# A change to a kernel

A Trainium2 kernel in raw Bass. Each change is traced through the code before it is run; then its result is given, and at the end why.

## The kernel

This version passes the check below. Parts that the changes do not touch are left out, as marked.

~~~python
from contextlib import ExitStack
import concourse.bass as bass
from concourse import mybir
F32 = mybir.dt.float32
BF16 = mybir.dt.bfloat16
F16 = mybir.dt.float16
I32 = mybir.dt.int32
ALU = mybir.AluOpType
ACT = mybir.ActivationFunctionType
AX_X = mybir.AxisListType.X
PE, DVE = mybir.EngineType.PE, mybir.EngineType.DVE
ds = bass.ds
# ... lines 13 to 17 left out
DW = D + 2
HE = H * DW
NB = -(-N // P)
NPAD = NB * P
TAIL = N - (NB - 1) * P
EC = 125
COLS = E // EC
CU = 8
# ... lines 26 to 34 left out
GS = 2
GROUPS = -(-((E + N + NB * (GS * P - 1)) // (GS * P)) // 16) * 16
# ... lines 37 to 39 left out
CROW = CT + 1
CR = H * CROW
# ... lines 42 to 62 left out
def later(g, n=1):
    return not isinstance(g, int) or g >= n
def reused(j):
    return later(j)
def snapped(eng, value):
    return value if isinstance(value, int) else eng.snap(value)
def pipeline(eng, groups, stages, unroll=2, number=False):
    ahead, behind = max(lead for lead, _ in stages), min(lead for lead, _ in stages)
    def at(turn, s):
        numbers = {}
        for lead, fn in stages:
            q = s + lead
            if isinstance(turn, int) and not 0 <= unroll * turn + q < groups:
                continue
            if not number:
                fn(turn + q // unroll, q % unroll)
                continue
            if q not in numbers:
                numbers[q] = snapped(eng, unroll * turn + q)
            fn(turn + q // unroll, q % unroll, numbers[q])
    first = -(-(unroll - behind) // unroll)
    last = (groups - ahead) // unroll
    for t in range(-ahead, unroll * first):
        at(t // unroll, t % unroll)
    with eng.Fori(first, last) as i:
        for s in range(unroll):
            at(i, s)
    for t in range(unroll * last, groups - behind):
        at(t // unroll, t % unroll)
class Carver:
    def __init__(self, area):
        self.area, self.at = area, 0
    def __call__(self, words, dtype=F32, parts=P):
        assert self.at + words <= self.area.shape[1], (self.at, words, self.area.shape)
        v = self.area[0:parts, self.at:self.at + words]
        self.at += words
        return v if dtype == F32 else v.bitcast(dtype)
class Core:
    def __init__(self, nc, ctx):
# ... lines 102 to 115 left out
        self.valid = sb("valid", [P, NB], F32)
        self.ident = sb("ident", [P, P], F32)
# ... lines 118 to 128 left out
        self.psum = ctx.enter_context(nc.psum_tensor("bank", [P, 8 * 512], F32))
        self.bank = [self.psum[:, i * 512:(i + 1) * 512] for i in range(8)]
        def dram(name, shape, dt):
            return nc.dram_tensor(name, shape, dt, kind="Internal").ap()
        self.rec_d = dram("rec_by_dst", [SLOTS, 2], I32)
        self.lo_edge = dram("lo_edge", [COLS * P], F16)
        self.lo_slot = dram("lo_slot", [SLOTS], BF16)
        self.lo_slot_src = dram("lo_slot_src", [T_SRC * P], BF16)
        self.block_d = dram("block_d", [TILES], I32)
        self.block_s = dram("block_s", [TILES], I32)
        self.xl = dram("xl_table", [NPAD, HE], F32)
        self.kv = dram("kv_table", [NPAD, KV], F32)
        self.gates = dram("gates", [TILES, 4 * P], F32)
        self.rowgates = dram("rowgates", [2, TILES], F32)
        self.passing = []
    def sem(self, name):
        s = self.nc.alloc_semaphore(name)
        self.passing.append(s)
        return s
    def gather_sem(self, name):
        return self.ctx.enter_context(self.nc.semaphore(name))
    def recycle(self):
        with self.nc.Block() as block:
            @block.sync
            def _(sp):
                for s in self.passing:
                    sp.sem_clear(s)
        for s in self.passing:
            self.nc.release_semaphore(s)
        self.passing = []
def constants(k, io, by_src):
    nc = k.nc
    cut = Carver(k.node)
    row_i, part_i, tile_i = cut(P, I32), cut(1, I32), cut(TG, I32)
    fill_d = cut(2 * SLOTROW, I32)
    node_f, long_i = cut(NB), cut(T_SRC, I32)
    made, filled, order, stored = k.sem("c_iota"), k.sem("c_fill"), k.sem("c_order"), k.sem("c_stored")
    with nc.Block() as block:
        @block.gpsimd
        def _(pool):
            nc.gpsimd.iota(row_i, pattern=[[1, P]], base=0, channel_multiplier=0).then_inc(made, 1)
            nc.gpsimd.iota(part_i, pattern=[[1, 1]], base=0, channel_multiplier=1).then_inc(made, 1)
            nc.gpsimd.iota(tile_i, pattern=[[1, TG]], base=0, channel_multiplier=TG).then_inc(made, 1)
            nc.gpsimd.iota(k.node_i[:, :], pattern=[[P, NB]], base=0, channel_multiplier=1).then_inc(made, 1)
            nc.gpsimd.iota(long_i, pattern=[[1, T_SRC]], base=0, channel_multiplier=0).then_inc(made, 1)
        @block.vector
        def _(dve):
            do = Order(dve, order)
            do(nc.vector.memset(fill_d, 0))
            nc.vector.memset(fill_d.rearrange("p (s f) -> p s f", f=2)[:, :, 1:2], PAD_KEY).then_inc(filled, 1)
            dve.wait_ge(made, 5)
            do(nc.vector.tensor_copy(k.iota_f[:, :], row_i))
            do(nc.vector.tensor_copy(k.iota_b[:, :], row_i))
            do(nc.vector.tensor_copy(by_src.iota, long_i[0:EC, :]))
            do(nc.vector.tensor_copy(k.part_f[:, :], part_i))
            do(nc.vector.tensor_copy(k.tile_f[:, :], tile_i))
            do(nc.vector.tensor_copy(node_f, k.node_i[:, :]))
            do(nc.vector.tensor_scalar(k.valid[:, :], node_f, float(N), None, ALU.is_lt))
            do(nc.vector.tensor_scalar(k.ident[:, :], k.iota_f[:, :], k.part_f[:, 0:1], None, ALU.is_equal))
            do(nc.vector.tensor_scalar(k.upper[:, :], k.iota_f[:, :], k.part_f[:, 0:1], None, ALU.is_gt))
            do(nc.vector.tensor_scalar(k.lower[:, :], k.iota_f[:, :], k.part_f[:, 0:1], None, ALU.is_lt))
            do(nc.vector.memset(k.ones[:, :], 1.0))
        @block.sync
        def _(sp):
            sp.wait_ge(filled, 1)
            sp.dma_start(k.rec_d.rearrange("(p s) f -> p (s f)", p=P), fill_d).then_inc(stored, 16)
            sp.wait_ge(stored, 16)
def sort_by_dst(k, io, beside):
    nc = k.nc
    cut = Carver(k.node)
    HALF = CU // 2
    raw = {"src": cut(CU * EC, I32, RROWS), "dst": cut(CU * EC, I32, RROWS)}
    rows = {"src": cut(CU * EC, F32, RROWS), "dst": cut(CU * EC, F32, RROWS)}
    lo_i = cut(CU * EC, I32, RROWS)
    lo_b = cut(CU * P // 2, F16, RROWS)
    key = {"src": cut(COLS, F32, EC), "dst": cut(COLS, F32, EC)}
# ... lines 205 to 212 stand in the diff
    self_rec = far(2 * NB, I32).rearrange("p (b f) -> p b f", f=2)
    blk_f, blk_i = cut(TG), cut(TG, I32)
    junk = cut(NB)
    W = HALF * NB
    oh_lo = [cut(HALF * P // 2, BF16).rearrange("p (u m) -> p u m", u=HALF) for _ in range(2)]
    oh_hi = [cut(W // 2, BF16, EC) for _ in range(2)]
    hi3 = [v.rearrange("p (u m) -> p u m", u=HALF) for v in oh_hi]
    lo_bc = [cut(HALF * P, F16) for _ in range(HALF)]
    oh_loT = [cut(HALF * P // 2, F16) for _ in range(4)]
    coarse, fine = [cut(W // 2, F16) for _ in range(2)], [cut(W // 2, F16) for _ in range(2)]
    earlier = [cut(HALF * P // 2, BF16) for _ in range(2)]
    prod = [cut(W, F32, EC) for _ in range(2)]
    eye, off = cut(P // 2, F16), cut(HALF * P // 2, F16)
    one_row, middle_row = cut(P // 2, F16, 1), cut(W // 2, F16, 1)
    records = Records(k, beside.pay)
    pos_d = records.pos
    def one_hot_rows(out, part, col, width):
        shape = [EC, HALF, width]
        return nc.vector.tensor_tensor(out, k.iota_b[0:EC, 0:width].unsqueeze(1).to_broadcast(shape),
                                       part[:, ds(col, HALF)].unsqueeze(2).to_broadcast(shape), ALU.is_equal)
    loaded, order, lo_ready = k.sem("k_loaded"), k.sem("k_order"), k.sem("k_lo_ready")
    rows_ready, turned, stored, keys_done = k.sem("k_rows"), k.sem("k_turned"), k.sem("k_stored"), k.sem("k_copied")
    with nc.Block() as block:
        @block.sync
        def _(sp):
            for name in ("dst", "src"):
                sp.dma_start(raw[name], io[name].rearrange("(r e) -> r e", r=RROWS)).then_inc(loaded, 16)
            sp.wait_ge(lo_ready, 1)
            sp.dma_start(k.lo_edge.rearrange("(r e) -> r e", r=RROWS), lo_b).then_inc(stored, 16)
            sp.wait_ge(stored, 16)
        @block.vector
        def _(dve):
            do = Order(dve, order)
            dve.wait_ge(loaded, 32)
            nc.vector.tensor_copy(rows["dst"], raw["dst"]).then_inc(rows_ready, 1)
            nc.vector.tensor_copy(rows["src"], raw["src"]).then_inc(rows_ready, 1)
            do(nc.vector.memset(lo_b, float(2 * P)))
            do(nc.vector.tensor_scalar(lo_i, raw["dst"], P - 1, None, ALU.bitwise_and))
            nc.vector.tensor_copy(lo_b.rearrange("p (c e) -> p c e", e=P)[:, :, 0:EC],
                                  lo_i.rearrange("p (c e) -> p c e", e=EC)).then_inc(lo_ready, 1)
            for n, name in enumerate(("dst", "src")):
                for half in range(2):
                    dve.wait_ge(turned, 2 * n + half + 1)
                    dst = key[name].rearrange("p (r g) -> p g r", g=CU)[:, 4 * half:4 * half + 4, :]
                    do(nc.vector.tensor_copy(dst, k.bank[2 * n + half][0:EC, 0:4 * RROWS].rearrange("p (g r) -> p g r", g=4)))
            do(nc.vector.tensor_copy(beside.pay[:, :, 0], key["src"]))
            do(nc.vector.tensor_copy(beside.pay[:, :, 1], key["dst"]))
            do(nc.vector.tensor_copy(key_i, key["dst"]))
            do(nc.vector.tensor_scalar(part_i, key_i, P - 1, None, ALU.bitwise_and))
            do(nc.vector.tensor_copy(lo, part_i))
            do(nc.vector.tensor_scalar(part_i, key_i, 7, None, ALU.logical_shift_right))
            do(nc.vector.tensor_copy(hi, part_i))
            beside.key_blocks(do, key["src"])
        @block.tensor
        def _(pe):
            for n, name in enumerate(("dst", "src")):
                pe.wait_ge(rows_ready, n + 1)
                for half in range(2):
                    for g in range(4):
                        c = (4 * half + g) * EC
                        last = nc.tensor.transpose(k.bank[2 * n + half][0:EC, g * RROWS:(g + 1) * RROWS],
                                                   rows[name][:, c:c + EC], k.ident[0:RROWS, 0:RROWS])
# ... lines 275 to 288 stand in the diff
                    dve.wait_ge(oh_free[s], HU // 2 * i + n // 2 + 1)
                    c = HU * HALF * i + n * HALF
                    one_hot_rows(oh_lo[s][0:EC], lo, c, P)
                    one_hot_rows(hi3[s], hi, c, NB).then_inc(oh_ready[s], 1)
        @block.scalar
        def _(act):
            beside.count(act)
# ... lines 296 to 302 stand in the diff
                for n in range(HU):
# ... lines 304 to 310 stand in the diff
    blk_ready, stored, scattered = k.sem("t_blk"), k.sem("t_stored"), k.gather_sem("t_scat")
    with nc.Block() as block:
# ... lines 313 to 322 stand in the diff
                                       ALU.add))
            do(nc.vector.memset(one_row, 1.0))
            do(nc.vector.memset(middle_row, float(MIDDLE)))
            dve.wait_ge(summed, 1)
            block_tiles(k, do, k.bank[1][:, 0:NB], tot_i, tiles_f, tend, tbase, blk_f, blk_i, junk, GS)
            nc.vector.tensor_copy(blk_i, blk_f).then_inc(blk_ready, 1)
            do(nc.vector.scalar_tensor_tensor(out=start, in0=tbase, scalar=float(P), in1=k.bank[2][:, 0:NB],
                                              op0=ALU.mult, op1=ALU.add))
# ... lines 331 to 340 stand in the diff
        @block.tensor
        def _(pe):
            pe.wait_ge(cnt_ready, 1)
            nc.tensor.matmul(k.bank[1][:, 0:NB], k.ones[:, :], cnt, start=True, stop=True)
            nc.tensor.matmul(k.bank[2][:, 0:NB], k.upper[:, :], cnt, start=True, stop=True).then_inc(summed, 1)
        @block.sync
        def _(sp):
            sp.wait_ge(blk_ready, 1)
            sp.dma_start(k.block_d.rearrange("(p g) -> p g", p=P), blk_i).then_inc(stored, 16)
            sp.wait_ge(stored, 16)
    bc_ready = [k.sem(f"r_bc{s}") for s in range(HALF)]
    names = ("init", "coarse", "fine", "onehotT", "onehot", "flipped", "lo_rows", "matched", "earlier", "updated", "looked",
# ... lines 353 to 359 stand in the diff
    move_on_vector, move_on_scalar, move_on_tensor, move_on_sync = beside.permute()
    norm_on_sync, norm_on_scalar, norm_on_tensor, norm_on_vector, wait_features = norm_parts(
        k, k.feat[:, -2 * COLS - 4 * P:-2 * COLS], k.y2, k.node[:, 0:NPAD], k.node[:, NPAD:2 * NPAD], io["x"], "0")
    table_on_sync, table_on_scalar, table_on_tensor, table_on_vector = table_parts(*layer_tables(k, io, 1))
    sorted_src = k.sem("r_sorted")
    R = CU
    with nc.Block() as block:
        @block.sync
        def _(sp):
            def load_keys(j, s):
                if s % 2:
                    return
                h = R * j + s
                if reused(j):
                    sp.wait_ge(ohT_ready, h - R + 2)
                sp.dma_start(lo_bc[s // 2], k.lo_edge[ds(h * (HALF * P), 2 * HALF * P)].partition_broadcast(P)
                             ).then_inc(bc_ready[s // 2], 16)
            pipeline(sp, halves, [(0, load_keys)], R)
            beside.on_sync(sp)
            move_on_sync(sp)
            sp.sem_inc(sorted_src, 1)
            norm_on_sync(sp)
            table_on_sync(sp)
        @block.scalar
# ... lines 384 to 396 stand in the diff
                if later(h, 2):
                    act.wait_ge(updated, h - 1)
                nc.scalar.copy(oh_lo[s % 2].rearrange("p u m -> p (u m)"), flip[s % 2]).then_inc(lo_set, 1)
            def mark_earlier(j, s):
                h = R * j + s
                act.wait_ge(matched, h + 1)
# ... lines 403 to 409 stand in the diff
            wait_features(act)
# ... lines 411 to 417 stand in the diff
                if later(h, 2):
                    pe.wait_ge(lo_set, h - 1)
                for u in range(HALF):
                    last = nc.tensor.matmul(flip[s % 2][:, u * P:(u + 1) * P], oh_loT[s % 4][:, u * P:(u + 1) * P], eye,
                                            start=True, stop=True)
                last.then_inc(flipped, 1)
            def match_keys(j, s):
# ... lines 425 to 446 stand in the diff
                h = R * j + s
                if later(h, 2):
                    pe.wait_ge(multiplied, h - 1)
                nc.tensor.matmul(look[s % 2], one_row, middle_row, start=True, stop=True)
                for u in range(HALF):
                    for part in (coarse, fine):
                        nc.tensor.matmul(look[s % 2][:, u * NB:(u + 1) * NB], oh_loT[s % 4][:, u * P:(u + 1) * P],
                                         part[s % 2][:, u * NB:(u + 1) * NB], start=False, stop=True, skip_group_check=True)
            def count_earlier(j, s):
                h = R * j + s
                pe.wait_ge(earlier_set, h + 1)
                for u in range(HALF):
# ... lines 459 to 465 stand in the diff
            table_on_tensor(pe)
        @block.vector
        def _(dve):
            def high_rows(j, s):
                h = R * j + s
                if later(h, 2):
                    dve.wait_ge(looked, h - 1)
                    dve.wait_ge(multiplied, h - 1)
                one_hot_rows(hi3[s % 2], hi, snapped(dve, HALF * h), NB).then_inc(hi_set, 1)
            def key_columns(j, s):
                h = R * j + s
                if later(h, 4):
                    dve.wait_ge(looked, h - 3)
                dve.wait_ge(bc_ready[s // 2], 16 * j + 16)
                part = lo_bc[s // 2][:, s % 2 * HALF * P:(s % 2 + 1) * HALF * P]
                nc.vector.tensor_scalar(oh_loT[s % 4], part, k.part_f[:, 0:1], None, ALU.is_equal).then_inc(ohT_ready, 1)
            def split_table(j, s):
                h = R * j + s
# ... lines 484 to 490 stand in the diff
                if later(h, 2):
                    dve.wait_ge(ranked, h - 1)
                nc.vector.tensor_tensor(prod[s % 2], look[s % 2][0:EC, :], oh_hi[s % 2], ALU.mult).then_inc(multiplied, 1)
            def slots(j, s):
                h = R * j + s
                dve.wait_ge(multiplied, h + 1)
# ... lines 497 to 503 stand in the diff
            norm_on_vector(dve)
            table_on_vector(dve)
        @block.gpsimd
        def _(pool):
            for b in range(NB):
                n = P if b < NB - 1 else TAIL
                pool.indirect_dma_start(k.rec_d, bass.IndirectOffsetOnAxis(ap=self_pos[0:n, b:b + 1], axis=0),
                                        self_rec[0:n, b, :], None).then_inc(scattered, 16)
            records.write(pool, ranked)
            pool.wait_ge(scattered, 16 * NB)
class Records:
    def __init__(self, k, pay):
        self.k, self.pay = k, pay
        self.pos = k.gather_col[0:EC, 0:COLS]
        self.written = [k.gather_sem(f"r_written{s}") for s in range(DEEP)]
    def write(self, pool, ranked):
        k = self.k
        for c in range(COLS):
            n, turn = c % DEEP, c // DEEP
            if c % 4 == 0:
                pool.wait_ge(ranked, c // 4 + 1)
                pool.nop(nofuse=True)
            if turn:
                pool.wait_ge(self.written[n], 16 * turn)
                pool.nop(nofuse=True)
            pool.indirect_dma_start(k.rec_d, bass.IndirectOffsetOnAxis(ap=self.pos[:, c:c + 1], axis=0),
                                    self.pay[:, c, :], None).then_inc(self.written[n], 16)
        for n in range(DEEP):
            pool.wait_ge(self.written[n], 16 * (COLS // DEEP))
def block_tiles(k, do, total, tot_i, tiles_f, tend, tbase, blk_f, blk_i, junk, whole=1):
    nc = k.nc
    do(nc.vector.tensor_scalar(tot_i, total, float(whole * P - 1), None, ALU.add))
    do(nc.vector.tensor_scalar(tot_i, tot_i, 6 + whole, None, ALU.logical_shift_right))
    do(nc.vector.tensor_copy(tiles_f, tot_i))
    if whole > 1:
        do(nc.vector.tensor_scalar(tiles_f, tiles_f, float(whole), None, ALU.mult))
    do(nc.vector.tensor_tensor_scan(tend, k.ones[:, 0:NB], tiles_f, 0.0, ALU.mult, ALU.add))
    do(nc.vector.tensor_tensor(tbase, tend, tiles_f, ALU.subtract))
    for g in range(TG):
        do(nc.vector.tensor_scalar(junk, tend, k.tile_f[:, g:g + 1], None, ALU.is_le, ALU.add,
                                   accum_out=blk_f[:, g:g + 1]))
    do(nc.vector.tensor_scalar(blk_f, blk_f, float(NB - 1), None, ALU.min))
class SortBySrc:
    def __init__(self, k):
        self.k = k
        cut = Carver(k.feat)
        self.key_i, self.hi = cut(COLS, I32, EC), cut(COLS, F32, EC)
        self.away = [cut(COLS, F32, EC) for _ in range(2)]
        self.oh = [cut(COLS, F32, EC) for _ in range(2)]
        self.rank = cut(COLS, F32, EC)
        self.term = [cut(COLS, F32, EC) for _ in range(2)]
        self.lane, self.first = cut(NB, F32, EC), cut(NB, F32, EC)
        self.tot_i, self.tiles_f, self.tend, self.tbase = cut(NB, I32), cut(NB), cut(NB), cut(NB)
        self.blk_f, self.blk_i, self.junk = cut(TG), cut(TG, I32), cut(NB)
        self.pay = k.feat[0:EC, -2 * COLS:].bitcast(I32).rearrange("p (c f) -> p c f", f=2)
        self.iota = cut(T_SRC // 2, F16, EC)
        self.pos_i, self.part_i, self.dst_i = cut(COLS, I32, EC), cut(COLS, I32, EC), cut(COLS, I32, EC)
        self.lane_f, self.tile_f = cut(COLS, F32, EC), cut(COLS, F32, EC)
        self.piece = [cut(COLS, F32, EC) for _ in range(2)]
        self.to_tile = [cut(T_SRC // 2, F16, EC) for _ in range(MOVE)]
        self.to_lane = [cut(P, F16, EC) for _ in range(MOVE)]
        self.at_lane = [cut(P // 2, F16, EC) for _ in range(MOVE)]
        names = ("order", "away", "counted", "summed", "blk", "stored", "based", "oh", "term", "kept")
        (self.order, self.away_ready, self.counted, self.summed, self.blk_ready, self.stored, self.based, self.oh_ready,
         self.term_ready, self.kept) = (k.sem(f"s_{n}") for n in names)
        self.halves = [slice(0, COLS // 2), slice(COLS // 2, COLS)]
        self.total = [k.bank[0][0:EC, 0:COLS // 2], k.bank[1][0:EC, 0:COLS // 2]]
    def key_blocks(self, do, src_key):
        nc = self.k.nc
        do(nc.vector.tensor_copy(self.key_i, src_key))
        do(nc.vector.tensor_scalar(self.key_i, self.key_i, 7, None, ALU.logical_shift_right))
        do(nc.vector.tensor_copy(self.hi, self.key_i))
    def one_hot(self, act, n, b, out, **sums):
        nc, k, away = self.k.nc, self.k, self.away[n % 2]
        nc.scalar.activation(away, self.hi, ACT.Abs, scale=-1.0, bias=k.iota_f[0:EC, b:b + 1]).then_inc(self.away_ready, 1)
# ... lines 579 to 593 left out
    def on_vector(self, dve):
        k, nc, rank = self.k, self.k.nc, self.rank
        do = Order(dve, self.order)
        dve.wait_ge(self.summed, 1)
        block_tiles(k, do, k.bank[2][:, 0:NB], self.tot_i, self.tiles_f, self.tend, self.tbase, self.blk_f, self.blk_i,
                    self.junk)
        nc.vector.tensor_copy(self.blk_i, self.blk_f).then_inc(self.blk_ready, 1)
        do(nc.vector.scalar_tensor_tensor(out=self.first, in0=self.tbase[0:EC, :], scalar=float(P),
                                          in1=k.bank[2][0:EC, NB:2 * NB], op0=ALU.mult, op1=ALU.add))
# ... lines 603 to 612 left out
        for half, total in zip(self.halves, self.total):
            do(nc.vector.tensor_copy(self.pos_i[:, half], total))
    def on_tensor(self, pe):
# ... lines 616 to 620 left out
        for b in range(NB):
            pe.wait_ge(self.term_ready, b + 1)
            for half, total in zip(self.halves, self.total):
                last = nc.tensor.matmul(total, k.ident[0:EC, 0:EC], self.term[b % 2][:, half], start=b == 0, stop=True,
# ... lines 625 to 631 left out
    def permute(self):
# ... lines 633 to 635 left out
        cut = Carver(k.node)
        zero = cut(half // 2, F16, EC)
        low_f, high_f, both = cut(T_SRC), cut(T_SRC), cut(T_SRC, I32)
# ... lines 639 to 643 left out
        def on_vector(dve):
# ... lines 645 to 658 left out
            def shape(j, s, c):
                if later(c, MOVE):
# ... lines 661 to 666 left out
            pipeline(dve, COLS, [(0, shape)], MOVE, True)
# ... lines 668 to 690 left out
        def on_tensor(pe):
# ... lines 692 to 704 left out
            pipeline(pe, COLS, [(0, move)], MOVE, True)
            pe.wait_ge(lo_set, 1)
            for n in range(len(rows)):
                t = min(P, T_SRC - n * P)
                last = nc.tensor.transpose(k.bank[4 + n // 4][0:t, n % 4 * P:(n % 4 + 1) * P],
                                           k.lo_src[:, n * P:n * P + t], k.ident[:, :])
                if n % 4 == 3 or n == len(rows) - 1:
                    last.then_inc(turned, 1)
        def on_scalar(act):
            def scale(j, s, c):
                act.wait_ge(lane_set, c + 1)
                if later(c, MOVE):
# ... lines 717 to 721 left out
            pipeline(act, COLS, [(0, scale)], MOVE, True)
# ... lines 723 to 731 left out
def slot_tables(k, rec, block_dram, gathered, key, tag):
    nc = k.nc
    cut = Carver(k.wide)
# ... lines 735 to 744 left out
    of_group, moves, stay, at = cut(GROUPS, F32, 1), cut(GROUPS, F32, 1), cut(GROUPS, F32, 1), cut(GROUPS, F32, 1)
# ... lines 746 to 750 left out
    with nc.Block() as block:
# ... lines 752 to 768 left out
        def _(dve):
# ... lines 770 to 785 left out
            do(nc.vector.tensor_scalar(at, of_group, float(-NB), float(HE), ALU.add, ALU.mult))
            do(nc.vector.tensor_tensor(at, at, moves, ALU.mult))
            do(nc.vector.tensor_scalar(k.into_col[:, :], at, float(SPARE), None, ALU.add))
# ... lines 789 to 822 left out
        def _(pe):
            pe.wait_ge(rows_ready, 1)
            for n, rows in enumerate((node_f, lo_f)):
                for half, (g0, g1) in enumerate(((0, 4), (4, TG))):
                    for g in range(g0, g1):
                        last = nc.tensor.transpose(k.bank[2 * n + half][:, (g - g0) * P:(g - g0 + 1) * P],
                                                   rows[:, g * P:(g + 1) * P], k.ident[:, :])
# ... lines 830 to 848 left out
def center(k, do, dve, x, xc, square, mean, rstd, eps, sq_ready, squared, var_ready, rooted):
# ... lines 850 to 852 left out
    do(nc.vector.tensor_reduce(mean, x3, AX_X, ALU.add))
    do(nc.vector.tensor_scalar(mean, mean, 1.0 / D, None, ALU.mult))
    nc.vector.tensor_tensor(xc3, x3, mean.unsqueeze(2).to_broadcast([P, NB, D]), ALU.subtract).then_inc(sq_ready, 1)
    dve.wait_ge(squared, 1)
    do(nc.vector.tensor_reduce(rstd, square.rearrange("p (b d) -> p b d", d=D), AX_X, ALU.add))
# ... lines 858 to 863 left out
def norm_parts(k, work, x, rows, scratch, load, tag):
    nc = k.nc
    cut = Carver(work)
# ... lines 867 to 877 left out
    def on_scalar(act):
# ... lines 879 to 887 left out
        pipeline(act, NB, [(0, relu)])
    def on_tensor(pe):
        def turn(j, s):
# ... lines 891 to 893 left out
            nc.tensor.transpose(k.bank[s][:, 0:P], stage[s], k.ident[:, :]).then_inc(turned[s], 1)
        pipeline(pe, NB, [(0, turn)])
    def on_vector(dve):
        do = Order(dve, order)
# ... lines 898 to 905 left out
        pipeline(dve, NB, [(0, keep)])
# ... lines 907 to 912 left out
    on_sync, on_scalar, on_tensor, on_vector, _ = norm_parts(k, k.work, x, rows, scratch, load, tag)
# ... lines 914 to 920 left out
def table_parts(k, gathered_w, local_ws, gather_w, local_w, table, local, bias_rows, att, tag):
    nc = k.nc
    cut = Carver(k.work)
# ... lines 924 to 933 left out
    def on_sync(sp):
        for at, group in ((0, gathered_w), (gather_w, local_ws)):
            for v in group:
                if att is None:
                    sp.dma_start(w[:, at:at + v.shape[1]], v).then_inc(loaded, 16)
                else:
                    sp.dma_start(by_head(w[:, at:at + HE])[:, :, 0:D], v.rearrange("p (h d) -> p h d", h=H)
                                 ).then_inc(loaded, 16)
                at += v.shape[1]
# ... lines 943 to 950 left out
        pipeline(sp, NB, [(0, store)])
        for s in range(2):
            sp.wait_ge(stored[s], 16 * ((NB + 1 - s) // 2))
    def on_tensor(pe):
# ... lines 955 to 963 left out
        pipeline(pe, NB, [(0, products)])
    def on_scalar(act):
        def take(j, s):
            if reused(j):
                act.wait_ge(done[s], j)
            nc.scalar.copy(stage[s], k.hT[:, ds((2 * j + s) * P, P)]).then_inc(staged[s], 1)
        def copy(j, s):
            act.wait_ge(done[s], j + 1)
            if reused(j):
                act.wait_ge(stored[s], 16 * j)
            nc.scalar.copy(out[s], k.bank[s][:, 0:gather_w]).then_inc(copied[s], 1)
        pipeline(act, NB, [(1, take), (0, copy)])
    def on_vector(dve):
        do = Order(dve, order)
# ... lines 978 to 981 left out
        if att is not None:
            by_att = out[0][:, 0:HD].rearrange("p (h d) -> p h d", h=H)
            for v in (by_head(w[:, 0:HE]), by_head(w[:, HE:2 * HE]), by_head(bias[0])):
                do(nc.vector.tensor_tensor(by_att, v[:, :, 0:D], att_bc.rearrange("p (h d) -> p h d", h=H), ALU.mult))
                do(nc.vector.tensor_reduce(v[:, :, D], by_att, AX_X, ALU.add))
# ... lines 987 to 995 left out
        pipeline(dve, NB, [(0, keep)])
# ... lines 997 to 1004 left out
def gat_edges(k, att, tag):
    nc = k.nc
    groups, U = GROUPS, 2 * CG
    V = 4
    W = GS * HE
    cut = Carver(k.wide)
    ring = cut(U * W)
    ring4 = ring.rearrange("p (t h w) -> p t h w", h=H, w=DW)
    z = [cut(W) for _ in range(V)]
# ... lines 1014 to 1036 left out
    names = ("loaded", "order", "preset", "picked", "looked", "added", "weighed", "reduced", "placed", "weighted",
             "byvec", "summed", "acced", "fixed")
    (loaded, order, preset, picked, looked, added, weighed, reduced, placed, weighted, byvec, summed, acced,
# ... lines 1040 to 1046 left out
    with nc.Block() as block:
        @block.gpsimd
        def _(pool):
            def gather(j, s):
# ... lines 1051 to 1055 left out
                for u in range(GS):
                    at = s * W + u * HE
                    n = s % CG * GS + u
                    pool.indirect_dma_start(ring[:, at:at + HE], None, k.xl,
                                            bass.IndirectOffsetOnAxis(ap=index[s // CG][:, n:n + 1], axis=0)
                                            ).then_inc(gathered[s], 16)
            pipeline(pool, groups, [(0, gather)], U)
        @block.sync
        def _(sp):
# ... lines 1065 to 1075 left out
            def load_keys(j, s):
# ... lines 1077 to 1079 left out
                if later(g, 4):
# ... lines 1081 to 1084 left out
            def load_gates(j, s):
# ... lines 1086 to 1091 left out
                for h in range(H):
                    sp.dma_start(gate[n][h * CROW:h * CROW + CT, :], k.gates[ds(chunk(j, s) * CT, CT), :]
                                 ).then_inc(gate_set[n], 16)
                    for d in range(2):
                        at = d * CR + h * CROW + 1 - d
                        sp.dma_start(rowgate[n][0:1, at:at + CT], k.rowgates[d:d + 1, ds(chunk(j, s) * CT, CT)]
                                     ).then_inc(gate_set[n], 16)
            pipeline(sp, groups, [(12, load_index), (8, load_keys), (0, load_gates)], U)
        @block.tensor
        def _(pe):
            def look(j, s):
# ... lines 1103 to 1105 left out
                if later(g, 2):
# ... lines 1107 to 1114 left out
                last.then_inc(looked, 1)
            def sums(j, s):
# ... lines 1117 to 1120 left out
                if later(g, 2):
                    pe.wait_ge(acced, g - 1)
                for u in range(GS):
                    at = s * W + u * HE
                    last = nc.tensor.matmul(sums_in[s % 2], place[s % 2][:, u * P:(u + 1) * P], ring[:, at:at + HE],
                                            start=u == 0, stop=u == GS - 1)
                last.then_inc(summed, 1)
            def turn(j, s):
# ... lines 1129 to 1132 left out
                if later(c):
                    pe.wait_ge(shifted, c)
                pe.nop(nofuse=True)
                nc.tensor.transpose(rows_in, score[s // CG], k.ident[:, :]).then_inc(turned, 1)
            def turn_ends(j, s):
# ... lines 1138 to 1141 left out
                nc.tensor.transpose(ends_in[0], fwd[:, P - 1:P], k.ident[0:CR, 0:CR])
                nc.tensor.transpose(ends_in[1], bwd[:, 0:1], k.ident[0:CR, 0:CR]).then_inc(endsT, 1)
            def turn_carry(j, s):
# ... lines 1145 to 1148 left out
                nc.tensor.transpose(init_in[0], cfwd[:, 0:CR], k.ident[0:1, 0:1])
                nc.tensor.transpose(init_in[1], cbwd[:, 1:CR + 1], k.ident[0:1, 0:1]).then_inc(carryT, 1)
            def turn_back(j, s):
# ... lines 1152 to 1155 left out
                if later(c):
                    pe.wait_ge(weights, c)
                pe.nop(nofuse=True)
                nc.tensor.transpose(cols_in, ex, k.ident[0:CR, 0:CR])
                nc.tensor.matmul(fade_in, k.ones[0:1, :], fade, start=True, stop=True).then_inc(back, 1)
            pipeline(pe, groups, [(-2, turn), (2, look), (-2, turn_ends), (-12, sums), (-2, turn_carry), (-3, turn_back)], U)
        @block.scalar
        def _(act):
            def exps(j, s):
# ... lines 1165 to 1169 left out
                if later(c):
# ... lines 1171 to 1180 left out
            def reduce(j, s):
# ... lines 1182 to 1184 left out
                if s % CG == 0:
                    if later(c, 2):
# ... lines 1187 to 1189 left out
                for u in range(GS):
                    for h in range(H):
                        at = z[s % V][:, u * HE + h * DW:u * HE + (h + 1) * DW]
                        to = h * CROW + s % CG * GS + u
                        last = nc.scalar.activation(at, at, ACT.Copy, accum_out=score[s // CG][:, to:to + 1])
                last.then_inc(reduced, 1)
            pipeline(act, groups, [(-3, exps), (-11, weight), (0, reduce)], U)
        @block.vector
        def _(dve):
# ... lines 1199 to 1213 left out
            def picks(j, s):
# ... lines 1215 to 1218 left out
                if later(g, 4):
                    dve.wait_ge(looked, g - 2)
# ... lines 1221 to 1227 left out
            def add(j, s):
                g = U * j + s
                dve.wait_ge(gathered[s], 16 * GS * j + 16 * GS)
                dve.wait_ge(looked, g + 1)
                if later(g, V):
                    dve.wait_ge(reduced, g - V + 1)
                nc.vector.tensor_tensor(z[s % V].rearrange("p (u e) -> p u e", u=GS), pair[s % 2][:, :, 0:HE],
                                        ring[:, s * W:(s + 1) * W].rearrange("p (u e) -> p u e", u=GS), ALU.add
# ... lines 1236 to 1242 left out
            def places(j, s):
                g = U * j + s
                if later(g, 2):
# ... lines 1246 to 1255 left out
            def add_up(j, s):
                g = U * j + s
                at_start = not later(g)
# ... lines 1259 to 1265 left out
                if later(g):
# ... lines 1267 to 1306 left out
            def spread_fwd(j, s):
# ... lines 1308 to 1311 left out
                nc.vector.scalar_tensor_tensor(out=drop, in0=by_chunk(ends[:, 0:CR])[:, :, 0], scalar=gate[n][0:1, 0:1],
                                               in1=by_chunk(cbwd[:, 0:CR])[:, :, 0], op0=ALU.subtract, op1=ALU.subtract
# ... lines 1314 to 1326 left out
            def shift_rows(j, s):
# ... lines 1328 to 1331 left out
                if later(c):
                    dve.wait_ge(exped, c)
                nc.vector.tensor_tensor(shift, rows_in, peak, ALU.subtract).then_inc(shifted, 1)
# ... lines 1335 to 1346 left out
            pipeline(dve, groups, [(-13, add_up), (-2, scans), (-3, shift_rows), (1, add), (-2, sequence), (-11, places),
# ... lines 1348 to 1353 left out
def node_layer(k, row_biases, mats, outs, tag):
    nc = k.nc
    cut = Carver(k.work)
# ... lines 1357 to 1368 left out
    with nc.Block() as block:
# ... lines 1370 to 1378 left out
        def _(pe):
            pe.wait_ge(loaded, 16 * n_loads)
            def turn(j, s):
# ... lines 1382 to 1384 left out
                for h in range(H):
                    last = nc.tensor.transpose(k.bank[s][:, h * P:(h + 1) * P], rows[s][:, h * P:(h + 1) * P], k.ident[:, :])
# ... lines 1387 to 1396 left out
            pipeline(pe, NB, [(1, turn), (0, products)])
        @block.scalar
        def _(act):
            def copy(j, s):
                act.wait_ge(turned[s], j + 1)
                if reused(j):
                    act.wait_ge(done[s], j)
                nc.scalar.copy(turned_rows[s], k.bank[s][:, 0:HD]).then_inc(copied[s], 1)
            pipeline(act, NB, [(0, copy)])
        @block.vector
        def _(dve):
# ... lines 1408 to 1435 left out
            pipeline(dve, NB, [(2, biased), (0, keep)])
def batch_norm(k, y, gamma, beta, scale, shift, tag):
    nc = k.nc
    cut = Carver(k.work[:, 0:400])
# ... lines 1440 to 1443 left out
    with nc.Block() as block:
# ... lines 1445 to 1452 left out
        def _(dve):
# ... lines 1454 to 1464 left out
            do(nc.vector.tensor_tensor(shift, cols[:, 1:2], shift, ALU.subtract))
# ... lines 1466 to 1485 left out
def residual_rows(k, io, scale, shift):
    nc = k.nc
    cut = Carver(k.work)
# ... lines 1489 to 1492 left out
    with nc.Block() as block:
# ... lines 1494 to 1498 left out
        def _(act):
# ... lines 1500 to 1504 left out
            pipeline(act, NB, [(0, relu)])
        @block.tensor
        def _(pe):
            def turn(j, s):
# ... lines 1509 to 1511 left out
                nc.tensor.transpose(k.bank[s][:, 0:P], stage[s], k.ident[:, :]).then_inc(turned[s], 1)
            pipeline(pe, NB, [(0, turn)])
        @block.vector
        def _(dve):
            nc.vector.memset(xr[:, (NB - 1) * D:NB * D], 0.0).then_inc(cleared, 1)
            dve.wait_ge(loaded, 32)
            def add(j, s):
                at = ds((2 * j + s) * P, P)
                dve.wait_ge(turned[s], j + 1)
                nc.vector.tensor_tensor(k.y2[:, at], k.bank[s][:, 0:P], xr[:, at], ALU.add).then_inc(kept[s], 1)
            pipeline(dve, NB, [(0, add)])
def edge_attention(k, q_area, acc):
# ... lines 1524 to 1526 left out
    cut = Carver(k.wide)
# ... lines 1528 to 1538 left out
    names = ("cleared", "picked", "looked", "mult", "att", "clip", "exp", "weighed", "summed", "added")
    cleared, picked, looked, multiplied, att_set, clipped, exped, weighed, summed, added = (k.sem(f"f_{n}") for n in names)
    with nc.Block() as block:
        @block.gpsimd
        def _(pool):
            def gather(j, s):
                g = U * j + s
                pool.wait_ge(index_set[s], 16 * j + 16)
                if later(g, U):
# ... lines 1548 to 1552 left out
            pipeline(pool, groups, [(0, gather)], U)
        @block.sync
        def _(sp):
# ... lines 1556 to 1564 left out
            pipeline(sp, groups, [(0, load)], U)
        @block.tensor
        def _(pe):
            def look(j, s):
# ... lines 1569 to 1571 left out
                if later(g, 2):
                    pe.wait_ge(multiplied, g - 1)
                for u, at in enumerate(columns):
                    last = nc.tensor.matmul(k.bank[s % 2][:, u * P:(u + 1) * P], pick[s % 2][:, u * P:(u + 1) * P],
                                            q_area[:, ds(at, D)], start=True, stop=True)
                last.then_inc(looked, 1)
            def sums(j, s):
                g = U * j + s
                pe.wait_ge(weighed, g + 1)
                if later(g):
# ... lines 1582 to 1585 left out
            pipeline(pe, groups, [(2, look), (0, sums)], U)
        @block.scalar
        def _(act):
            def weights(j, s):
                g = U * j + s
                act.wait_ge(clipped, g + 1)
                if later(g, 2):
# ... lines 1593 to 1595 left out
            pipeline(act, groups, [(0, weights)], U)
        @block.vector
        def _(dve):
            nc.vector.memset(acc, 0.0).then_inc(cleared, 1)
            dve.wait_ge(cleared, 1)
            def picks(j, s, g):
                dve.wait_ge(lo_ready[s], 16 * j + 16)
                if later(g, 2):
                    dve.wait_ge(looked, g - 1)
                nc.vector.tensor_scalar(pick[s % 2], lo_bc[s], k.part_f[:, 0:1], None, ALU.is_equal).then_inc(picked, 1)
            def multiply(j, s, g):
                dve.wait_ge(gathered[s], 16 * G * j + 16 * G)
                dve.wait_ge(looked, g + 1)
                keys = kv[s].rearrange("p (u d) -> p u d", u=G)[:, :, 0:D]
                if later(g, 2):
# ... lines 1611 to 1614 left out
            def reduce(j, s, g):
                dve.wait_ge(multiplied, g + 1)
                if later(g, 2):
                    dve.wait_ge(exped, g - 1)
                nc.vector.tensor_reduce(att[s % 2], prod[s % 2].rearrange("p (q d) -> p q d", d=D // LH), AX_X,
# ... lines 1620 to 1623 left out
            def places(j, s, g):
                first = snapped(dve, g * G)
                if later(g, 2):
# ... lines 1627 to 1640 left out
            def add(u):
                def fn(j, s, g):
                    dve.wait_ge(summed, tile[0] + (u + 1))
                    if u > 0 or later(g):
# ... lines 1645 to 1648 left out
            pipeline(dve, groups, [(2, multiply), (0, find_columns), (0, add(0)), (2, reduce), (0, add(1)),
# ... lines 1650 to 1652 left out
    cut = Carver(k.work)
# ... lines 1654 to 1735 left out
~~~

## The check

Each version is built for the chip and then run in the instruction-level simulator with its race detector on. The run must end, and the outputs must be finite and agree with the reference within bounds. A version can fail by a data race, a semaphore race, a deadlock, NaN or inf, wrong values, a read of memory that it has not written, or a refusal by the build. The simulator fills memory that was never written with NaN and refuses most reads of bytes that still belong to an earlier tile.

## Change 1, to the kernel above

~~~diff
--- before.py
+++ after.py
@@ -205,8 +205,9 @@
     key_i = cut(COLS, I32, EC)
     part_i = cut(COLS, I32, EC)
     lo, hi = cut(COLS // 2, BF16, EC), cut(COLS // 2, BF16, EC)
-    cnt4, cnt, start = cut(HALF * NB), cut(NB), cut(NB)
-    table0 = cut(HALF * NB)
+    CLASSES = 2 * HALF
+    cnt8, cnt, start = cut(CLASSES * NB), cut(NB), cut(NB)
+    table0 = cut(CLASSES * NB)
     tot_i, tiles_f, tend, tbase = cut(NB, I32), cut(NB), cut(NB), cut(NB)
     far = Carver(k.feat[:, -2 * COLS - 4 * P - 3 * NB:-2 * COLS - 4 * P])
     self_pos = far(NB, I32)
@@ -275,14 +276,14 @@
                     last.then_inc(turned, 1)
     oh_ready = [k.sem(f"h_ready{s}") for s in range(2)]
     oh_free, blank = [k.sem(f"h_free{s}") for s in range(2)], k.sem("h_blank")
-    counts = k.bank[0][:, 0:W]
+    counts = k.bank[0][:, 0:2 * W]
     halves = COLS // HALF
     HU = 8
     with nc.Block() as block:
         @block.vector
         def _(dve):
-            nc.vector.memset(cnt4[:, NB:W], 0.0)
-            nc.vector.tensor_copy(cnt4[:, 0:NB], k.valid[:, :]).then_inc(blank, 1)
+            nc.vector.memset(cnt8[:, NB:2 * W], 0.0)
+            nc.vector.tensor_copy(cnt8[:, 0:NB], k.valid[:, :]).then_inc(blank, 1)
             with dve.Fori(0, halves // HU) as i:
                 for n in range(HU):
                     s = n % 2
@@ -296,7 +297,7 @@
         @block.tensor
         def _(pe):
             pe.wait_ge(blank, 1)
-            nc.tensor.matmul(counts, k.ident[:, :], cnt4, start=True, stop=True)
+            nc.tensor.matmul(counts, k.ident[:, :], cnt8, start=True, stop=True)
             for s in range(2):
                 pe.sem_inc(oh_free[s], 1)
             with pe.Fori(0, halves // HU) as i:
@@ -304,7 +305,8 @@
                     s = n % 2
                     pe.wait_ge(oh_ready[s], HU // 2 * i + n // 2 + 1)
                     for u in range(HALF):
-                        last = nc.tensor.matmul(counts[:, u * NB:(u + 1) * NB], oh_lo[s][0:EC, u, :], hi3[s][:, u, :],
+                        at = s * W + u * NB
+                        last = nc.tensor.matmul(counts[:, at:at + NB], oh_lo[s][0:EC, u, :], hi3[s][:, u, :],
                                                 start=False, stop=True, skip_group_check=True)
                     last.then_inc(oh_free[s], 1)
     order, cnt_ready, summed = k.sem("t_order"), k.sem("t_cnt"), k.sem("t_summed")
@@ -313,10 +315,8 @@
         @block.vector
         def _(dve):
             do = Order(dve, order)
-            do(nc.vector.tensor_copy(cnt4, counts))
-            do(nc.vector.tensor_tensor(cnt, cnt4[:, 0:NB], cnt4[:, NB:2 * NB], ALU.add))
-            do(nc.vector.tensor_tensor(junk, cnt4[:, 2 * NB:3 * NB], cnt4[:, 3 * NB:W], ALU.add))
-            nc.vector.tensor_tensor(cnt, cnt, junk, ALU.add).then_inc(cnt_ready, 1)
+            do(nc.vector.tensor_copy(cnt8, counts))
+            nc.vector.tensor_reduce(cnt, cnt8.rearrange("p (u m) -> p m u", m=NB), AX_X, ALU.add).then_inc(cnt_ready, 1)
             do(nc.vector.tensor_copy(eye, k.ident[:, :]))
             off3 = off.rearrange("p (u e) -> p u e", u=HALF)
             do(nc.vector.tensor_scalar(off3, k.upper[:, :].unsqueeze(1).to_broadcast([P, HALF, P]), -1.0, None,
@@ -331,10 +331,10 @@
             do(nc.vector.scalar_tensor_tensor(out=table0[:, 0:NB], in0=start, scalar=-float(MIDDLE), in1=k.valid[:, :],
                                               op0=ALU.add, op1=ALU.add))
             do(nc.vector.scalar_tensor_tensor(out=table0[:, NB:2 * NB], in0=start, scalar=-float(MIDDLE),
-                                              in1=cnt4[:, 0:NB], op0=ALU.add, op1=ALU.add))
-            for u in range(2, HALF):
+                                              in1=cnt8[:, 0:NB], op0=ALU.add, op1=ALU.add))
+            for u in range(2, CLASSES):
                 do(nc.vector.tensor_tensor(table0[:, u * NB:(u + 1) * NB], table0[:, (u - 1) * NB:u * NB],
-                                           cnt4[:, (u - 1) * NB:u * NB], ALU.add))
+                                           cnt8[:, (u - 1) * NB:u * NB], ALU.add))
             do(nc.vector.tensor_copy(self_rec[:, :, 0], k.node_i[:, :]))
             do(nc.vector.tensor_copy(self_rec[:, :, 1], k.node_i[:, :]))
             do(nc.vector.tensor_copy(self_pos, start))
@@ -353,7 +353,7 @@
              "multiplied", "ranked")
     (inited, coarse_set, fine_set, ohT_ready, hi_set, flipped, lo_set, matched, earlier_set, updated, looked, multiplied,
      ranked) = (k.sem(f"r_{n}") for n in names)
-    run = k.bank[3][:, 0:W]
+    run = [k.bank[2 + n][:, 0:W] for n in range(2)]
     look = [k.bank[4 + n][:, 0:W] for n in range(2)]
     match = [k.bank[6 + n][:, 0:HALF * P] for n in range(2)]
     flip = [k.bank[n][:, 0:HALF * P] for n in range(2)]
@@ -384,13 +384,12 @@
         def _(act):
             def round_table(j, s):
                 h = R * j + s
-                if later(h):
-                    act.wait_ge(updated, h)
+                if later(h, 2):
+                    act.wait_ge(updated, h - 1)
+                    act.wait_ge(looked, h - 1)
                 else:
-                    act.wait_ge(inited, 1)
-                if later(h, 2):
-                    act.wait_ge(looked, h - 1)
-                nc.scalar.copy(coarse[s % 2], run).then_inc(coarse_set, 1)
+                    act.wait_ge(inited, s + 1)
+                nc.scalar.copy(coarse[s % 2], run[s % 2]).then_inc(coarse_set, 1)
             def keep_rows(j, s):
                 h = R * j + s
                 act.wait_ge(flipped, h + 1)
@@ -403,7 +402,7 @@
                 if later(h, 2):
                     act.wait_ge(looked, h - 1)
                 nc.scalar.activation(earlier[s % 2], match[s % 2], ACT.Relu).then_inc(earlier_set, 1)
-            pipeline(act, halves, [(0, round_table), (1, keep_rows), (1, mark_earlier)], R)
+            pipeline(act, halves, [(1, round_table), (1, keep_rows), (1, mark_earlier)], R)
             beside.on_scalar(act)
             move_on_scalar(act)
             norm_on_scalar(act)
@@ -411,7 +410,8 @@
             table_on_scalar(act)
         @block.tensor
         def _(pe):
-            nc.tensor.matmul(run, k.ident[:, :], table0, start=True, stop=True).then_inc(inited, 1)
+            for n in range(2):
+                nc.tensor.matmul(run[n], k.ident[:, :], table0[:, n * W:(n + 1) * W], start=True, stop=True).then_inc(inited, 1)
             def flip_keys(j, s):
                 h = R * j + s
                 pe.wait_ge(ohT_ready, h + 1)
@@ -425,22 +425,20 @@
                 h = R * j + s
                 if later(h, 2):
                     pe.wait_ge(earlier_set, h - 1)
-                nc.tensor.matmul(match[s % 2], eye, off, start=True, stop=True)
+                for _ in range(2):
+                    nc.tensor.matmul(match[s % 2], eye, off, start=True, stop=True)
                 for u in range(HALF):
                     keys = oh_loT[s % 4][:, u * P:(u + 1) * P]
                     last = nc.tensor.matmul(match[s % 2][:, u * P:(u + 1) * P], keys, keys, start=False, stop=True,
                                             skip_group_check=True)
                 last.then_inc(matched, 1)
-            def keep_clock(j, s):
-                for _ in range(1):
-                    nc.tensor.matmul(k.bank[2], eye, off, start=True, stop=True)
             def update(j, s):
                 h = R * j + s
                 pe.wait_ge(hi_set, h + 1)
                 pe.wait_ge(lo_set, h + 1)
                 pe.wait_ge(fine_set, h + 1)
                 for u in range(HALF):
-                    last = nc.tensor.matmul(run[:, u * NB:(u + 1) * NB], oh_lo[s % 2][0:EC, u, :], hi3[s % 2][:, u, :],
+                    last = nc.tensor.matmul(run[s % 2][:, u * NB:(u + 1) * NB], oh_lo[s % 2][0:EC, u, :], hi3[s % 2][:, u, :],
                                             start=False, stop=True, skip_group_check=True)
                 last.then_inc(updated, 1)
             def look_up(j, s):
@@ -459,7 +457,7 @@
                     last = nc.tensor.matmul(look[s % 2][:, u * NB:(u + 1) * NB], earlier[s % 2][0:EC, u * P:(u + 1) * P],
                                             hi3[s % 2][:, u, :], start=False, stop=True, skip_group_check=True)
                 last.then_inc(looked, 1)
-            pipeline(pe, halves, [(1, flip_keys), (1, match_keys), (0, keep_clock), (0, update), (0, look_up), (0, count_earlier)], R)
+            pipeline(pe, halves, [(1, flip_keys), (1, match_keys), (0, update), (0, look_up), (0, count_earlier)], R)
             beside.on_tensor(pe)
             move_on_tensor(pe)
             norm_on_tensor(pe)
@@ -484,7 +482,7 @@
                 dve.wait_ge(coarse_set, h + 1)
                 if later(h, 2):
                     dve.wait_ge(looked, h - 1)
-                nc.vector.tensor_tensor(fine[s % 2], run, coarse[s % 2], ALU.subtract).then_inc(fine_set, 1)
+                nc.vector.tensor_tensor(fine[s % 2], run[s % 2], coarse[s % 2], ALU.subtract).then_inc(fine_set, 1)
             def read_table(j, s):
                 h = R * j + s
                 dve.wait_ge(looked, h + 1)
@@ -497,7 +495,7 @@
                 with nc.allow_low_precision(reason="a slot is a whole number below 2**24"):
                     nc.vector.tensor_reduce(pos_d[:, ds(HALF * h, HALF)], prod[s % 2].rearrange("p (u m) -> p u m", u=HALF),
                                             AX_X, ALU.add).then_inc(ranked, 1)
-            pipeline(dve, halves, [(0, split_table), (-1, read_table), (2, key_columns), (-1, slots), (1, high_rows)], R)
+            pipeline(dve, halves, [(-1, read_table), (1, split_table), (2, key_columns), (-1, slots), (1, high_rows)], R)
             beside.on_vector(dve)
             move_on_vector(dve)
             dve.wait_ge(sorted_src, 1)
~~~

### Trace

1. The diff, hunk by hunk.
- Carve: `cnt4` becomes `cnt8`. `cnt8` and `table0` go from 4·NB to 8·NB words each (HALF = 8 // 2 = 4, CLASSES = 8).
- Count block: `counts` is 2·W = 8·NB columns of bank 0. The memset is widened, the seed matmul is wider, and each half adds into `s * W + u * NB`.
- Totals block: one `tensor_reduce` replaces three adds, and the table chain runs u = 2..7.
- Rank block setup: `run` becomes banks 2 and 3.
- ACT: `round_table` has new waits, reads `run[s % 2]`, and its lead goes from 0 to 1.
- PE: two seed matmuls each increment `inited`; the match preset is issued twice; `keep_clock` is removed; `update` writes `run[s % 2]`.
- DVE: `split_table` reads `run[s % 2]`, its lead goes from 0 to 1, and it now follows `read_table`.

2. Carve. Growth is 8·NB words in `k.node`. The size of `k.node` is set in left-out lines, so its total cannot be formed; `Carver` asserts on overflow. All later carves shift together and are named by variable. No `cnt4` name remains in a printed line, and `junk` is still used by `block_tiles`.

3. Does `counts` fit one bank? A bank holds 512 fp32, so 8·NB ≤ 512 needs NB ≤ 64. N is not printed. The node features alone take several NPAD-wide arrays (`k.hT`, `k.y2`, two in `k.node`), which favours a moderate NB without proving it. This remains a residual build risk.

4. Count block bits. The seed `nc.tensor.matmul(counts, k.ident[:, :], cnt8, start=True` covers all 2·W columns. The Trainium skill's PSUM page says `first_mm` clears the bank's bits and sets those it writes, so every later `start=False` product accumulates. `cnt8` is fully written: NB..8·NB by the memset and 0..NB by the copy whose increment is `blank`. The memset is earlier on VectorE's strict FIFO, and PE waits `blank` 1.

5. Do count classes match rank classes? In counting, half h = 8i + n has s = n % 2, the parity of h. In ranking, h = 8j + s and `run[s % 2]` has the same parity. `table0[:, n * W:(n + 1) * W]` puts classes 0..3 in run[0] and 4..7 in run[1], as `s * W` does in `counts`. They agree.

6. Table values. `cnt8` class 0 includes the self edge through `k.valid`. Class 0 starts at start + valid; class 1 at start + cnt8[0]; class u at the previous start plus cnt8[u-1], up to u = 7 using cnt8[6]. Class intervals are therefore disjoint and end at start + cnt. The reduction views `"p (u m) -> p m u"`, sums the innermost 8 and yields [P, NB] in fp32; `do` orders it after the copy. Its `cnt_ready` increment is what PE awaits. Edge order inside a node changes, which only reorders later sums.

7. Does the table still include everything earlier? Half h uses `run[h % 2]`, to which only halves h-2, h-4, ... add. `round_table(h)` waits `updated` ≥ h-1, i.e. updates 0..h-2 complete. `count_earlier` still handles a column's own edges. A slot is therefore class base plus earlier edges of that class.

8. ACT pipeline bounds: all leads are 1, so ahead = behind = 1. first = ceil(7/8) = 1 and last = (halves - 1) // 8 = halves/8 - 1. The prologue t = -1..7 makes h = 0..8. Trip i makes 8i+1..8i+8. The epilogue t = halves-8..halves-2 makes h = halves-7..halves-1. No half is missed or repeated. At h = 0 and 1 the branch waits `inited` 1 and 2; PE completes its matmuls in program order, so each value names its own bank.

9. DVE bounds: leads are -1, 1, 2, -1, 1, so ahead = 2, behind = -1, first = 2, as before. Step -2 issues key_columns(0). Step -1 issues split(0), key(1), high_rows(0).

10. Deadlock at the first trips? PE seeds, then step -1 flip(0) needs `ohT_ready` 1 from DVE step -2; match(0) follows. ACT step -1: round(0) on `inited` 1, keep(0) on `flipped` 1, mark(0) on `matched` 1. DVE split(0) gets `coarse_set` 1. PE step 0: flip(1) needs key(1), issued in DVE step -1; update(0) needs hi, lo and fine at 1, all supplied. ACT step 0: round(1) on `inited` 2. DVE step 0: split(1). ACT step 1: round(2) needs `updated` 1 and `looked` 1, from PE step 0. The start moves.

11. A middle step t. ACT round(t+1) needs `updated` t and `looked` t, both from PE step t-1. PE step t-1's count needs `earlier_set` t, from ACT step t-1. DVE split(t+1) needs `coarse_set` t+2 from ACT step t, and high_rows(t+1) needs `multiplied` t, from read_table(t-1) earlier in that DVE step. PE step t's update needs `fine_set` t+1 from DVE step t-1, and its flip(t+1) needs key(t+1) of that same step. Every dependence points to an earlier step or an earlier stage. At the end, no new stages remain and read/slots for the last half follow `looked`. No cycle.

12. Race on `run`? update(h) writes the bank that ACT round(h) and DVE split(h) read. update waits `fine_set` h+1, and split waited `coarse_set` h+1, so both reads are finished. The next reader, round(h+2), waits `updated` h+1; split(h+2) inherits that through `coarse_set`. ACT and DVE reads of one bank are ordered by `coarse_set`; round(h+1) uses the other bank. No same-bank overlap is found.

13. Reuse of `coarse` and `fine`. round(h) overwrites what look_up(h-2) and split(h-2) read; `looked` h-1 covers the former, `updated` h-1 covers split through update's `fine_set` wait. split(h) overwrites `fine` after `looked` h-1. Could look_up(h) precede fine(h)? update(h), just ahead on PE, waits it.

14. Bank 2 neighbours. The removed `keep_clock` held no wait. Bank 2's former reader computes `start` in the previous Block. `beside.on_tensor` runs after PE's last update, which waits for the last `fine_set`, so no rank read of bank 2 is pending when the sort by source reuses it. Its own lines are partly left out.

15. Double preset: two identical `start=True` writes to `match[s % 2]`, after `earlier_set` h-1; the second overwrites, leaving bits set for the key products. Harmless.

16. Weighing. The riskiest new access is `split_table` reading `run[s % 2]` one step ahead while PE updates. On its own bank it is closed by `pe.wait_ge(fine_set, h + 1)` and by ACT's `act.wait_ge(updated, h - 1)`; the update of the half before writes the other bank. The remaining doubts are the carve size and 8·NB ≤ 512, neither decidable from the printed lines. The forecast is a pass.

Verdict before the run: it passes the check (chance of passing: 84 in 100).

### Result

The version passed the check.

## Why change 1 passed

A near version failed with a data race:

~~~text
PsumBankConflict: PSUM bank conflict (core 0): Activation READ(bank) and the earlier PE WRITE(bank) both use PSUM bank 3, partitions 0-31, and nothing orders them: the earlier instruction is PE instruction #843 and engine Activation is only synchronized with PE instructions through #829.
Prior Instruction I-1613 :  PE Matmult out=[dt.float32@bank_set+1683:[[4096, 128], [1, 49]]] in=[dt.bfloat16@node_area_set+22481:[[39000, 125], [1, 49]], dt.bfloat16@node_area_set+21694:[[39000, 125], [1, 128]]] start_tensor_calc=False stop_tensor_calc=True tile_size=(128, 128) tile_position=(0, 0)  update:S[r_updated]++1
[cut]
~~~

From that version to this one (the hunks that bear on the fault; one other is left out):

~~~diff
--- before.py
+++ after.py
@@ -354,6 +354,5 @@
     (inited, coarse_set, fine_set, ohT_ready, hi_set, flipped, lo_set, matched, earlier_set, updated, looked, multiplied,
      ranked) = (k.sem(f"r_{n}") for n in names)
-    tables = k.bank[3][:, 0:2 * W]
-    run = [tables[:, n * W:(n + 1) * W] for n in range(2)]
+    run = [k.bank[2 + n][:, 0:W] for n in range(2)]
     look = [k.bank[4 + n][:, 0:W] for n in range(2)]
     match = [k.bank[6 + n][:, 0:HALF * P] for n in range(2)]
@@ -390,5 +389,5 @@
                     act.wait_ge(looked, h - 1)
                 else:
-                    act.wait_ge(inited, 1)
+                    act.wait_ge(inited, s + 1)
                 nc.scalar.copy(coarse[s % 2], run[s % 2]).then_inc(coarse_set, 1)
             def keep_rows(j, s):
@@ -412,5 +411,6 @@
         @block.tensor
         def _(pe):
-            nc.tensor.matmul(tables, k.ident[:, :], table0, start=True, stop=True).then_inc(inited, 1)
+            for n in range(2):
+                nc.tensor.matmul(run[n], k.ident[:, :], table0[:, n * W:(n + 1) * W], start=True, stop=True).then_inc(inited, 1)
             def flip_keys(j, s):
                 h = R * j + s
@@ -432,7 +433,4 @@
                                             skip_group_check=True)
                 last.then_inc(matched, 1)
-            def keep_clock(j, s):
-                for _ in range(1):
-                    nc.tensor.matmul(k.bank[2], eye, off, start=True, stop=True)
             def update(j, s):
                 h = R * j + s
@@ -460,5 +458,5 @@
                                             hi3[s % 2][:, u, :], start=False, stop=True, skip_group_check=True)
                 last.then_inc(looked, 1)
-            pipeline(pe, halves, [(1, flip_keys), (1, match_keys), (0, keep_clock), (0, update), (0, look_up), (0, count_earlier)], R)
+            pipeline(pe, halves, [(1, flip_keys), (1, match_keys), (0, update), (0, look_up), (0, count_earlier)], R)
             beside.on_tensor(pe)
             move_on_tensor(pe)
~~~

The place likeliest to break is `nc.scalar.copy(coarse[s % 2], run[s % 2])`. `round_table(h)` now waits for `updated` ≥ h-1, so update(h-1) may still be writing on PE while ACT reads. The line that keeps this right is `run = [k.bank[2 + n][:, 0:W] for n in range(2)]`: consecutive halves use different banks. The same bank is protected too, because update(h) waits for `fine_set` h+1 and round(h+2) waits for `updated` h+1.

The near version kept both tables in `k.bank[3][:, 0:2 * W]`. Its message names a PE write with `update:S[r_updated]` and an Activation read, both in bank 3. The write starts at column 1683 - 1536 = 147 = 3·49, the last piece of run[0]. The reader's instruction is cut; likely it is `round_table` of the next odd half, reading the disjoint columns of run[1].

The deciding rule is in the message and on the skill's PSUM page: two engines on one bank and quadrant must be ordered, even at different columns. Before change 1 there was one table, and `act.wait_ge(updated, h)` ordered every read after every earlier update. Bank 2 became free for a table when `keep_clock`, which wrote it, was removed.

On a chip. No chip run of this version is shown, and a pass in the simulator leaves that open.

The trace in hindsight. The forecast was right. Step 12 decided it: update(h) waits for the reads of its bank, and round(h+1) uses the other bank.

Step 11 is false at "needs `earlier_set` t, from ACT step t-1". count(t-1) needs mark(t-1), and with lead 1 that runs in ACT step t-2. ACT step t-1 runs mark(t); the conclusion of no cycle survives.

Step 16 names `split_table` as the riskiest access; the near version's message names an Activation read instead.

Steps 2 and 3 left the carve and 8·NB ≤ 512 open, as those lines are left out. The pass settles the carve, and the message's 49-column pieces give NB = 49, so 392 columns fit.

To carry over. When a change splits a PSUM accumulator in two and relaxes a reader's wait to cover only its own half, check that the halves lie in different banks, since disjoint columns of one bank still conflict between engines.
